# A change to a kernel

A Trainium2 kernel in raw Bass. Each change is traced through the code before it is run; then its result is given, and at the end why.

## The inputs

The reference program's inputs, by name, type and shape:

~~~text
x: float32 [8, 112, 512]
ctx_2048: float32 [8, 375, 512]
L0_xattn_q_w: float32 [512, 512]
L0_xattn_q_b: float32 [512]
L0_xattn_k_w: float32 [512, 512]
L0_xattn_k_b: float32 [512]
L0_xattn_v_w: float32 [512, 512]
L0_xattn_v_b: float32 [512]
L0_xattn_k_img_w: float32 [512, 512]
L0_xattn_k_img_b: float32 [512]
L0_xattn_v_img_w: float32 [512, 512]
L0_xattn_v_img_b: float32 [512]
L0_xattn_o_w: float32 [512, 512]
L0_xattn_o_b: float32 [512]
L0_xattn_norm_q_w: float32 [512]
L0_xattn_norm_k_w: float32 [512]
L0_xattn_norm_k_img_w: float32 [512]
L0_ffn_W1: float32 [8, 512, 1024]
L0_ffn_b1: float32 [8, 1024]
L0_ffn_W2: float32 [8, 1024, 1024]
L0_ffn_b2: float32 [8, 1024]
L0_ffn_W3: float32 [8, 1024, 512]
L0_ffn_b3: float32 [8, 512]
L0_ffn_Wg: float32 [512, 8]
L0_ffn_bg: float32 [8]
~~~

## The kernel

This version passes the check below. Parts that the changes do not touch are left out, as marked.

~~~python
from contextlib import ExitStack
import concourse.bass as bass
from concourse import mybir
F32 = mybir.dt.float32
F32R = mybir.dt.float32r
U32 = mybir.dt.uint32
I32 = mybir.dt.int32
ALU = mybir.AluOpType
ACT = mybir.ActivationFunctionType
AX = mybir.AxisListType
P = 128
B, L, D = 8, 112, 512
NC = D // P
NH, HD = 16, 32
IMG, KEYS = 257, 375
TXT = KEYS - IMG
IMGE = IMG + 1
KT = 3
TAIL = KEYS - 2 * P
KP = KEYS + 1
TOK = L + KEYS
E, H = 8, 1024
T = B * L
BLOCK = 256
MAX_BLOCKS = (2 * T - E) // BLOCK + E
REGION = 9 * P
ROW = 528
FAR = 4096
PIECE = 2048
PIECES = 8
LN_EPS, RMS_EPS = 1e-5, 1e-6
WQ, WKI, WK, WVI, WV, WO = range(6)
V_QB, V_KB, V_KIB, V_VB, V_VIB, V_NQ, V_NK, V_NKI = range(8)
BIG = ("k0", "k1", "kt", "o", "qt", "k2", "k3", "v0", "v1", "v2")
FILL = {0: [("k0", 0, 4)], 1: [("k1", 0, 4)], 2: [("kt", 0, 2)], 3: [("kt", 2, 4)], 4: [("o", 0, 2), ("kx", 0, 1)],
        5: [("o", 2, 3), ("xT", 0, 1), ("o", 3, 4)], 6: [("qt", 0, 2)], 7: [("qt", 2, 4)], 8: [("k2", 0, 4), ("q", 0, 1)], 9: [("k3", 0, 4)],
        10: [("v0", 0, 2)], 11: [("v0", 2, 4), ("ms", 0, 1)], 12: [("v1", 0, 2)], 13: [("rb", 0, 1), ("v1", 2, 4)],
        14: [("v2", 0, 2)], 15: [("v2", 2, 4)]}
EVACUATE_AT = {1: ["k0"], 2: ["k1"], 4: ["kt"], 5: ["xT"], 8: ["qt"], 9: ["k2"], 12: ["v0"], 13: ["rb"], 14: ["v1"]}
CHUNKS = [range(0, 4), range(4, 8)] + [range(8 + 2 * i, 10 + 2 * i) for i in range(4)]
KEYS_AT = {14: (1, 0), 0: (2, -1), 1: (3, -1)}
ORDER = (WKI, WK, WQ, WVI, WV, WO)
WEIGHTS_AT = {2: 2, 7: 3, 11: 4, 15: 5}
KEYS_HIGH_AT = {1: 1, 5: 2, 8: 3}
KEYS_LOW_AT = {2: 1, 6: 2, 10: 3}
SQUARES_AT = {1: "k0", 2: "k1", 5: "kx", 9: "k2", 10: "k3"}
LAG = 2
FIRST, LAST, DONE = 0, B - 1, B
def tile_use(name, b):
    i = BIG.index(name)
    o = BIG.index("o")
    each = len(BIG)
    if b <= FIRST:
        g = (each - 1) * (b - FIRST + 1) + i - (i > o)
    else:
        g = 2 * (each - 1) + each * (min(b, LAST) - 1) + (i if b < LAST else b - LAST)
    return g % 2, g // 2
FULL = -(-T // BLOCK)
PARTS = (slice(0, IMGE), slice(IMG, KEYS))
FILLS = BLOCK // P
def cross_attention_moe(nc, x, ctxT, ctx_last, wT, vecs, o_b, wg, bg, experts, b12, b3, out):
    with ExitStack() as ctx:
        def sb(name, shape, dt=F32):
            return ctx.enter_context(nc.sbuf_tensor(name, shape, dt))
        def psum(name, shape):
            return ctx.enter_context(nc.psum_tensor(name, shape, F32))
        def sem(name):
            return ctx.enter_context(nc.semaphore(name))
        slots_d = nc.dram_tensor("slots_d", (E * REGION, ROW), F32).ap()
        rows_out = out.rearrange("b l d -> (b l) d")
        vlast_d = nc.dram_tensor("vlast_d", (B, D), F32).ap()
# ... lines 72 to 79 left out
        a2 = sb("a2", [P, 2, NC, L], F32R)
# ... lines 81 to 83 left out
        vbias, nq = sb("vbias", [P, NC]), sb("nq", [P, NC])
# ... lines 85 to 98 left out
        def part(n):
            off[0] += n
            return scr[:, off[0] - n:off[0]]
# ... lines 102 to 108 left out
        kH = kq[:, 0:2 * KP].rearrange("p (c k) -> p c k", c=2)
        kL = kq[:, 2 * KP:4 * KP].rearrange("p (c k) -> p c k", c=2)
        qH, qL = (kq[:, 4 * KP + i * NC * L:4 * KP + (i + 1) * NC * L].rearrange("p (c q) -> p c q", c=NC) for i in range(2))
# ... lines 112 to 144 left out
        before = scr[:, 384:384 + 16 * E].rearrange("p (j e) -> p j e", e=E)
# ... lines 146 to 155 left out
        EH = [w2[:, i * PIECE:(i + 1) * PIECE] for i in range(4)]
        EL = [w2[:, (4 + i) * PIECE:(5 + i) * PIECE] for i in range(4)]
# ... lines 158 to 162 left out
        tiles = psum("tiles", [P, 2, 512])
        scores = psum("scores", [P, 4, 512])
        ptb = psum("ptb", [P, 512])
        pvb = psum("pvb", [P, 512])
        hid = [tiles[:, 0, :], tiles[:, 1, :], ptb[:, :], pvb[:, :]]
        xTb = scores[:, 0:2, :]
        yb = scores[:, 2:4, :]
        S = {n: sem(n) for n in (
            "vec_in", "small_in", "aggr", "held", "wh_done", "wl_done", "xl_in", "xlh", "xll", "consts", "zeroed", "zero_stored",
            "vbias_done", "nq_done", "vlast_mm", "vlast_sb", "vlast_out",
            "x_in", "c_in", "ch0_done", "ch1_done", "cl_done", "xr_in", "xr_ob", "ln1_stats", "ln1_mv", "ln1_var", "ln1_rstd", "xn_done",
            "ln2_stats", "ln2_mv", "ln2_var", "ln2_rstd", "xh_done",
            "squares", "xT_mm", "kx_mm", "q_mm", "ms_mm", "rb_mm", "xT_read", "kx_read", "q_read", "ms_read", "rb_read", "sum_a", "sum_b", "r_done", "rms_done", "q_done", "k_done", "qh_done", "ql_done", "kh_done", "kl_done",
            "s_ready", "max_done", "exp_done", "inverted", "normal_img", "normal_txt", "t_ready", "pt_done",
            "pv_ready", "a_done", "ah_done", "al_done", "x1_stored",
            "xg_done", "gate_in", "lg_done", "lg_max", "xt_done", "gate_ready", "g_exp", "g_inv", "g_weights", "g_top", "g_topi", "g_index", "g_sel", "g_mask",
            "g_sofar", "rank_ready", "rank_read", "slot_sum", "slotu_done", "table", "count_ready", "fill_ready", "filled", "slots_done", "b3_in",
            "share_set", "gathered", "row_done", "added",
            "eh_done", "el_done", "y_piece", "hid_ready", "gel_done", "hh_done", "hl_done",
            "xs_in", "xT_ready", "xTh_done", "xTl_done", "y_sb")}
        tile_ready = [sem(f"tile_ready{i}") for i in range(2)]
        tile_free = [sem(f"tile_free{i}") for i in range(2)]
        wraw_in = [sem(f"wraw_in{i}") for i in range(2)]
        raw_in = [sem(f"raw_in{i}") for i in range(4)]
        scattered = [sem(f"scattered{i}") for i in range(2)]
        vrow_in = [sem(f"vrow_in{i}") for i in range(2)]
        def taken(eng, name, b):
            bank, cnt = tile_use(name, b)
            eng.wait_ge(tile_free[bank], cnt + 1)
        block = ctx.enter_context(nc.Block())
        def bodies(body):
            for b in range(-1, DONE + 1):
                body(b, b % 2)
        fixed = lambda b, v: b == v
        has_prep = lambda b: b < LAST
        has_tail = lambda b: b > FIRST
        has_route = lambda b: b > FIRST + 1
        has_heads = lambda b: not (fixed(b, -1) or fixed(b, DONE))
        has = lambda name, b: (has_tail if name == "o" else has_prep)(b)
        c_part = lambda halves: (halves[0], halves[1][:, :, 1:TAIL])
        @block.sync
        def _(sp):
# ... lines 205 to 215 left out
            def next_context(b):
                sp.wait_ge(S["ch0_done"], b + 2)
                sp.wait_ge(S["ch1_done"], b + 2)
                sp.wait_ge(S["cl_done"], 2 * (b + 2))
                sp.dma_start(cr, ctxT[b + 2]).then_inc(S["c_in"], 16)
            def body(b, p):
# ... lines 222 to 237 left out
                if fixed(b, LAST):
                    sp.wait_ge(S["pv_ready"], NC * LAST)
                    sp.wait_ge(S["cl_done"], 2 * B)
                    sp.wait_ge(S["k_done"], NC * B)
# ... lines 242 to 250 left out
            bodies(body)
            sp.wait_ge(S["pv_ready"], NC * B)
            sp.dma_start(raw[3], experts[0, 3]).then_inc(raw_in[3], 16)
            sp.wait_ge(scattered[0], 32 * (B // 2))
# ... lines 255 to 286 left out
        def _(pool):
# ... lines 288 to 300 left out
            def rstd(b_count, mv, ve, rs, tag):
                pool.wait_ge(S[tag + "_mv"], b_count)
                pool.tensor_tensor(ve[0:L, :], mv[0:L, 1:2], lneps[0:L, :], ALU.add).then_inc(S[tag + "_var"], 1)
                pool.wait_ge(S[tag + "_var"], b_count)
                pool.tensor_tensor(rs[0:L, :], ve[0:L, :], mhalf[0:L, 0:1], ALU.pow).then_inc(S[tag + "_rstd"], 1)
            def square(name, b, p):
                if name in ("q", "kx"):
                    pool.wait_ge(S[name + "_read"], b + 2)
                else:
                    taken(pool, name, b)
                if name == "q":
                    to, of = sq[:, :, 0:L], qn[:, 1 - p, :, :]
                elif name == "kx":
                    to, of = sq[:, :, L + IMG:TOK], kn[1 - p][:, :, IMG:KEYS]
                else:
                    c = int(name[1])
                    to, of = sq[:, c, L:L + IMG], kn[1 - p][:, c, 0:IMG]
                pool.tensor_tensor(to, of, of, ALU.mult).then_inc(S["squares"], 1)
            def split_keys(b, p, c):
                pool.wait_ge(S["k_done"], NC * b + c + 1)
                if not (fixed(b, 0) and c < 2):
                    pool.wait_ge(S["s_ready"], NC * b + c - 1)
                pool.tensor_copy(kH[:, c % 2, :], kn[p][:, c, :]).then_inc(S["kh_done"], 1)
            def split_queries(b, p):
                pool.wait_ge(S["q_done"], b + 1)
                if not fixed(b, 0):
                    pool.wait_ge(S["s_ready"], NC * b)
                pool.tensor_copy(qH, qn[:, p, :, :]).then_inc(S["qh_done"], 1)
            def attended_high(b, g):
                pool.wait_ge(S["a_done"], NC * b + g + 1)
                pool.tensor_copy(a2[:, 0, g, :], af[:, :]).then_inc(S["ah_done"], 1)
            def split_ctx_high(n, i):
                pool.wait_ge(S["c_in"], 16 * (n + 1))
                taken(pool, ("v1", "v2")[i], n - 2)
                pool.tensor_copy(c_part(cH)[i], cr[:, :, PARTS[i]]).then_inc(S[("ch0_done", "ch1_done")[i]], 1)
            def fill_overflow():
                pool.wait_ge(S["zeroed"], 3)
                pool.wait_ge(S["fill_ready"], 1)
                for t in range(FILLS):
                    for e in range(E):
                        pool.indirect_dma_start(
                            out=slots_d, out_offset=bass.IndirectOffsetOnAxis(ap=fillu[:, t, e:e + 1], axis=0),
                            in_=rows[:, 0, :], in_offset=None).then_inc(S["filled"], 16)
# ... lines 344 to 362 left out
            def scatter(r):
                pool.wait_ge(S["slotu_done"], r + 1)
                for c in range(2):
                    pool.indirect_dma_start(
                        out=slots_d, out_offset=bass.IndirectOffsetOnAxis(ap=slotu[0:L, r % 2, c:c + 1], axis=0),
                        in_=rows[0:L, r % 2, :], in_offset=None).then_inc(scattered[r % 2], 16)
            def body(b, p):
                if fixed(b, -1):
                    rstd(1, mv1, ve1, rs1, "ln1")
                for h in range(NH):
                    if h == 0 and has_prep(b) and not fixed(b, -1):
                        split_ctx_high(b + 1, 1)
                    if h in KEYS_HIGH_AT and has_heads(b):
                        split_keys(b, p, KEYS_HIGH_AT[h])
                    if h == 1 and has_prep(b) and not fixed(b, -1):
                        pool.wait_ge(S["ms_read"], b + 1)
                    if h in SQUARES_AT and has_prep(b):
                        square(SQUARES_AT[h], b, p)
                    if h == 3 and has_tail(b):
                        attended_high(b - 1, 3)
                        if fixed(b, FIRST + 1):
                            pool.wait_ge(S["small_in"], 64)
                        pool.wait_ge(S["xr_in"], 16 * b)
                        pool.tensor_tensor(xr[0:L, :], xr[0:L, :], obr[0:L, :], ALU.add).then_inc(S["xr_ob"], 1)
                    if h == (8 if fixed(b, DONE) else 4) and has_route(b):
                        if fixed(b, FIRST + 2):
                            pool.wait_ge(S["zero_stored"], 16 * E)
                        scatter(b - 2)
                    if h in (7, 11, 15) and has_heads(b):
                        attended_high(b, (h - 7) // 4)
                    if h == 7 and has_tail(b):
                        rstd(b, mv2, ve2, rs2, "ln2")
                    if h == 9 and has_prep(b):
# ... lines 396 to 422 left out
        def _(act):
            def split_weights(i):
                act.wait_ge(wraw_in[i % 2], 16 * (i // 2 + 1))
                act.activation(wH(ORDER[i]), raw_w[i % 2], ACT.Copy).then_inc(S["wh_done"], 1)
# ... lines 427 to 433 left out
            def evacuate(name, b, p):
                if name == "xT":
                    act.wait_ge(S["xT_mm"], b + 2)
                    act.activation(xs2[:, 0, :, :], pvb[:, 0:NC * L].rearrange("p (c q) -> p c q", c=NC),
                                   ACT.Copy).then_inc(S["xh_done"], 1)
                    return
                if name == "rb":
                    act.wait_ge(S["rb_mm"], b + 2)
                    if not fixed(b, -1):
                        act.wait_ge(S["k_done"], NC * (b + 1))
                    act.activation(rms[:, :], pvb[:, 0:TOK], ACT.Copy).then_inc(S["rb_read"], 1)
                    return
                bank, cnt = tile_use(name, b)
                act.wait_ge(tile_ready[bank], cnt + 1)
                if name in ("v0", "v1", "v2"):
                    t = int(name[1])
                    rows = P if t < 2 else TAIL
                    act.activation(vn[1 - p][0:rows, t, :], tiles[0:rows, bank, :], ACT.Copy).then_inc(tile_free[bank], 1)
                if name in ("qt", "kt"):
                    rows = L if name == "qt" else TXT
                    act.activation(xn[0:rows, :], tiles[0:rows, bank, :], ACT.Copy).then_inc(tile_free[bank], 1)
                if name in ("k0", "k1", "k2", "k3"):
                    c = int(name[1])
                    bias = vec[:, V_KIB, c:c + 1]
                    act.activation(kn[1 - p][:, c, 0:IMG], tiles[:, bank, 0:IMG], ACT.Identity, bias=bias).then_inc(tile_free[bank], 1)
            def weigh(b, p, h):
                s, g = h % 4, (h // 4) % 2
                act.wait_ge(S["max_done"], (NH * b + h) // 2 + 1)
                if not (fixed(b, 0) and h < 4):
                    act.wait_ge(S["t_ready"], NH * b + h - 3)
                act.activation(probs[0:L, s, 0:IMG], scores[0:L, s, 0:IMG], ACT.Exp,
                               bias=nmax[0:L, g, s, 0:1], accum_out=sums[0:L, g, s, 0:1])
                act.activation(probs[0:L, s, IMG:KEYS], scores[0:L, s, IMG:KEYS], ACT.Exp,
                               bias=nmax[0:L, g, s, 1:2], accum_out=sums[0:L, g, s, 1:2]).then_inc(S["exp_done"], 1)
            def normalise(b, h):
                s, g = h % 4, (h // 4) % 2
                act.wait_ge(S["inverted"], NH * b + h + 1)
                act.activation(probs[0:L, s, 0:IMG], probs[0:L, s, 0:IMG], ACT.Copy,
                               scale=rsum[0:L, g, s, 0:1]).then_inc(S["normal_img"], 1)
            def take_transposed(b, h):
                act.wait_ge(S["t_ready"], NH * b + h + 1)
                if not (fixed(b, 0) and h < 8):
                    act.wait_ge(S["pv_ready"], NC * b + h // 4 - 1)
                act.activation(probT[:, h % 8, :, :], ptb[:, 0:KT * L].rearrange("p (t q) -> p t q", t=KT),
                               ACT.Copy).then_inc(S["pt_done"], 1)
            def gate_exp(r):
                act.wait_ge(S["lg_max"], r + 1)
                act.activation(ex[0:L, :], lg[0:L, :], ACT.Exp, bias=lmax[0:L, :], accum_out=gsum[0:L, :]).then_inc(S["g_exp"], 1)
            def convert(use, slot):
                act.wait_ge(raw_in[slot], 16 * (use + 1))
                act.activation(EH[slot], raw[slot], ACT.Copy).then_inc(S["eh_done"], 1)
            def body(b, p):
                for h in range(NH):
                    if fixed(b, -1) and h in WEIGHTS_AT:
                        split_weights(WEIGHTS_AT[h])
                    if h == 10 and has_prep(b):
                        evacuate("k3", b, p)
                    if h % 4 and has_heads(b):
                        weigh(b, p, h)
                    if h == 0 and has_tail(b):
                        normalise(b - 1, NH - 1)
                    if h and has_heads(b):
                        normalise(b, h - 1)
                    if h < LAG:
                        if has_tail(b):
                            take_transposed(b - 1, NH - LAG + h)
                    elif has_heads(b):
                        take_transposed(b, h - LAG)
                    if h == 0 and has_heads(b):
                        evacuate("v2", b - 1, 1 - p)
                    for name in EVACUATE_AT.get(h, ()):
                        if has_prep(b):
                            evacuate(name, b, p)
                    if h == 12 and has_tail(b):
                        act.wait_ge(S["gate_in"], b)
                        act.activation(xt, pvb[:, 0:NC * L].rearrange("p (c q) -> p c q", c=NC), ACT.Copy).then_inc(S["xt_done"], 1)
                    if h % 4 == 0 and has_heads(b):
                        weigh(b, p, h)
                    if h == 0 and has_route(b):
                        gate_exp(b - 2)
                    if fixed(b, DONE) and h == 3:
                        for pc in range(3):
                            convert(0, pc)
                    if fixed(b, -1) and h == 15:
                        act.wait_ge(S["vlast_mm"], 1)
                        act.activation(vlast, pvb[0:B, :], ACT.Copy).then_inc(S["vlast_sb"], 1)
                        act.wait_ge(S["vbias_done"], 1)
            bodies(body)
            gate_exp(LAST)
            def split_input(j):
                act.wait_ge(S["xT_ready"], j + 1)
                act.activation(xTH, xTb[:, :, :].rearrange("p b (c n) -> p (b c) n", n=BLOCK), ACT.Copy).then_inc(S["xTh_done"], 1)
# ... lines 526 to 550 left out
        def _(dve):
# ... lines 552 to 561 left out
            dve.wait_ge(S["vec_in"], 16)
            dve.tensor_scalar(nq[:, :], vec[:, V_NQ, :], float(HD) ** -0.5, None, ALU.mult).then_inc(S["nq_done"], 1)
            dve.tensor_tensor(vbias[:, :], vec[:, V_VB, :], vec[:, V_VIB, :], ALU.add).then_inc(S["vbias_done"], 1)
            def split_ctx_low(n, i):
                dve.wait_ge(S[("ch0_done", "ch1_done")[i]], n)
                dve.tensor_tensor(c_part(cL)[i], cr[:, :, PARTS[i]], c_part(cH)[i].bitcast(F32), ALU.subtract).then_inc(S["cl_done"], 1)
            def ln_stats(count, src, st, mv, tag):
                dve.bn_stats(st[0:L, :], src[0:L, :]).then_inc(S[tag + "_stats"], 1)
                dve.wait_ge(S[tag + "_stats"], count)
                dve.sem_inc(S["aggr"], 1)
                dve.bn_aggr(mv[0:L, :], st[0:L, :]).then_inc(S[tag + "_mv"], 1)
            def ln_apply(count, dst, src, mv, rs, tag, done):
                dve.wait_ge(S[tag + "_rstd"], count)
                dve.tensor_scalar(dst, src[0:L, :], mv[0:L, 0:1], rs[0:L, 0:1], ALU.subtract, ALU.mult).then_inc(S[done], 1)
            def split_weights(i):
                dve.wait_ge(S["wh_done"], i + 1)
                dve.tensor_tensor(wL(ORDER[i]), raw_w[i % 2], wH(ORDER[i]).bitcast(F32), ALU.subtract).then_inc(S["wl_done"], 1)
# ... lines 579 to 587 left out
            def normalise_keys(p, c):
                k = kn[p][:, c, :]
                dve.scalar_tensor_tensor(k[:, 0:IMG], k[:, 0:IMG], vec[:, V_NKI, c:c + 1], rms[:, L:L + IMG], ALU.mult, ALU.mult)
                dve.scalar_tensor_tensor(k[:, IMG:KEYS], k[:, IMG:KEYS], vec[:, V_NK, c:c + 1], rms[:, L + IMG:TOK],
                                         ALU.mult, ALU.mult).then_inc(S["k_done"], 1)
            def take_o(b):
                bank, cnt = tile_use("o", b)
                if not fixed(b, FIRST + 1):
                    dve.wait_ge(S["x1_stored"], 16 * (b - 1))
                dve.wait_ge(tile_ready[bank], cnt + 1)
                dve.wait_ge(S["xr_ob"], b)
                dve.tensor_tensor(x1[0:L, :], tiles[0:L, bank, :], xr[0:L, :], ALU.add).then_inc(tile_free[bank], 1)
            def take_x(b):
                dve.wait_ge(S["xh_done"], b + 2)
                dve.tensor_tensor(xs2[:, 1, :, :], pvb[:, 0:NC * L].rearrange("p (c q) -> p c q", c=NC),
                                  xs2[:, 0, :, :].bitcast(F32), ALU.subtract).then_inc(S["xT_read"], 1)
            def take_q(b, p):
                dve.wait_ge(S["q_mm"], b + 2)
                dve.tensor_tensor(qn[:, 1 - p, :, :], pvb[:, 0:NC * L].rearrange("p (c q) -> p c q", c=NC),
                                  vec[:, V_QB, :].unsqueeze(2).to_broadcast([P, NC, L]), ALU.add).then_inc(S["q_read"], 1)
            def take_kx(b, p):
                dve.wait_ge(S["kx_mm"], b + 2)
                dve.tensor_tensor(kn[1 - p][:, :, IMG:KEYS], pvb[:, 0:NC * TXT].rearrange("p (c k) -> p c k", c=NC),
                                  vec[:, V_KB, :].unsqueeze(2).to_broadcast([P, NC, TXT]), ALU.add).then_inc(S["kx_read"], 1)
            def take_ms(b):
                dve.wait_ge(S["ms_mm"], b + 2)
                dve.tensor_scalar(msb[:, :], pvb[:, 0:4], 1.0 / D, RMS_EPS, ALU.mult, ALU.add).then_inc(S["ms_read"], 1)
            def normalise_queries(b, p):
                dve.wait_ge(S["rb_read"], b + 2)
                for c in range(NC):
                    q = qn[:, 1 - p, c, :]
                    last = dve.scalar_tensor_tensor(q, q, nq[:, c:c + 1], rms[:, 0:L], ALU.mult, ALU.mult)
                last.then_inc(S["q_done"], 1)
            def add_squares(b, i):
                dve.wait_ge(S["squares"], (NC + 2) * (b + 2) - 1 + i)
                dve.tensor_tensor(sq[:, i, :], sq[:, i, :], sq[:, i + 2, :], ALU.add).then_inc(S["sum_a"], 1)
            def add_sums(b):
                dve.wait_ge(S["sum_a"], 2 * (b + 2))
                dve.tensor_tensor(sq[:, 0, :], sq[:, 0, :], sq[:, 1, :], ALU.add).then_inc(S["sum_b"], 1)
            def split_keys_low(b, p, c):
                dve.wait_ge(S["kh_done"], NC * b + c + 1)
                dve.tensor_tensor(kL[:, c % 2, :], kn[p][:, c, :], kH[:, c % 2, :].bitcast(F32), ALU.subtract).then_inc(S["kl_done"], 1)
            def split_queries_low(b, p):
                dve.wait_ge(S["qh_done"], b + 1)
                dve.tensor_tensor(qL, qn[:, p, :, :], qH.bitcast(F32), ALU.subtract).then_inc(S["ql_done"], 1)
            def maxima(b, g, i):
                dve.wait_ge(S["s_ready"], NC * b + g + 1)
                of = nmax[0:L, g % 2, 2 * i:2 * i + 2, :]
                dve.tensor_reduce(of[:, :, 0], scores[0:L, 2 * i:2 * i + 2, 0:IMG], AX.X, ALU.max, negate=True)
                dve.tensor_reduce(of[:, :, 1], scores[0:L, 2 * i:2 * i + 2, IMG:KEYS], AX.X, ALU.max, negate=True).then_inc(S["max_done"], 1)
            def invert_sums(b, h):
                dve.wait_ge(S["exp_done"], NH * b + h + 1)
                s, g = h % 4, (h // 4) % 2
                dve.reciprocal(rsum[0:L, g, s, :], sums[0:L, g, s, :]).then_inc(S["inverted"], 1)
                dve.wait_ge(S["inverted"], NH * b + h + 1)
                dve.tensor_scalar(probs[0:L, s, IMG:KEYS], probs[0:L, s, IMG:KEYS], rsum[0:L, g, s, 1:2], None,
                                  ALU.mult).then_inc(S["normal_txt"], 1)
            def attended(b, g):
                dve.wait_ge(S["pv_ready"], NC * b + g + 1)
                dve.tensor_scalar(af[:, :], pvb[:, 0:L], vbias[:, g:g + 1], None, ALU.add).then_inc(S["a_done"], 1)
            def attended_low(b, g):
                dve.wait_ge(S["ah_done"], NC * b + g + 1)
                dve.tensor_tensor(a2[:, 1, g, :], af[:, :], a2[:, 0, g, :].bitcast(F32), ALU.subtract).then_inc(S["al_done"], 1)
            def convert(q, slot):
                dve.wait_ge(S["eh_done"], q + 1)
                dve.tensor_tensor(EL[slot], raw[slot], EH[slot].bitcast(F32), ALU.subtract).then_inc(S["el_done"], 1)
            bc = lambda ap, shape: ap.to_broadcast(shape)
            def gate_weights(r):
                dve.wait_ge(S["g_exp"], r + 1)
                dve.reciprocal(grec[0:L, :], gsum[0:L, :]).then_inc(S["g_inv"], 1)
                dve.tensor_copy(rows[0:L, r % 2, D:D + 1].bitcast(U32), ids[0:L, r:r + 1])
                dve.wait_ge(S["g_inv"], r + 1)
                dve.tensor_scalar(weights_of(r % 2), ex[0:L, :], grec[0:L, 0:1], None, ALU.mult).then_inc(S["g_weights"], 1)
                dve.wait_ge(S["g_weights"], r + 1)
                dve.max(top[0:L, :], weights_of(r % 2)).then_inc(S["g_top"], 1)
            def gate_choice(r):
                dve.wait_ge(S["g_top"], r + 1)
                dve.max_index(topi[0:L, :], top[0:L, :], weights_of(r % 2)).then_inc(S["g_topi"], 1)
                dve.wait_ge(S["g_topi"], r + 1)
                dve.tensor_copy(tif[0:L, :], topi[0:L, 0:2]).then_inc(S["g_index"], 1)
                dve.wait_ge(S["g_index"], r + 1)
                dve.tensor_tensor(sel[0:L], bc(tif[0:L, :].unsqueeze(2), [L, 2, E]), bc(iota[0:L, 0:E].unsqueeze(1), [L, 2, E]),
                                  ALU.is_equal).then_inc(S["g_sel"], 1)
                dve.wait_ge(S["g_sel"], r + 1)
                dve.tensor_tensor(msk[0:L, :], sel[0:L, 0, :], sel[0:L, 1, :], ALU.add).then_inc(S["g_mask"], 1)
            def gate_slots(r):
                dve.wait_ge(S["rank_ready"], r + 1)
                dve.tensor_tensor(pick[0:L], bc(pvb[0:L, 0:E].unsqueeze(1), [L, 2, E]), sel[0:L], ALU.mult).then_inc(S["rank_read"], 1)
                dve.tensor_tensor(sofar[0:L, :], sofar[0:L, :], msk[0:L, :], ALU.add).then_inc(S["g_sofar"], 1)
                dve.wait_ge(S["rank_read"], r + 1)
                dve.tensor_reduce(slotf[0:L, :], pick[0:L], AX.X, ALU.add).then_inc(S["slot_sum"], 1)
                dve.wait_ge(S["slot_sum"], r + 1)
                dve.tensor_copy(slotu[0:L, r % 2, :], slotf[0:L, :]).then_inc(S["slotu_done"], 1)
            def table_constants():
                number8 = iota[:, 0:E]
                dve.tensor_tensor(notbelow, bc(number8.unsqueeze(2), [P, E, E]), bc(number8.unsqueeze(1), [P, E, E]), ALU.is_ge)
                dve.tensor_scalar(blocks, iota[:, 0:16], float(BLOCK), None, ALU.mult)
                dve.tensor_scalar(places, iota[:, 0:FILLS], float(P), pidx[:, 0:1], ALU.mult, ALU.add)
                for k in range(FULL):
                    last = dve.tensor_scalar(steps_at[:, :, k], number8, float(REGION), float(k * BLOCK), ALU.mult, ALU.add)
                last.then_inc(S["table"], 1)
            def body(b, p):
                for h in range(NH):
                    if fixed(b, -1) and h in WEIGHTS_AT:
                        split_weights(WEIGHTS_AT[h])
                    if fixed(b, -1) and h == 15:
                        dve.wait_ge(S["wl_done"], 6)
                        dve.memset(probs[:, :, KEYS:KT * P], 0.0)
                    if h == 0 and has_tail(b):
                        invert_sums(b - 1, NH - 1)
                    if h and has_heads(b):
                        invert_sums(b, h - 1)
                    if h % 4 == 0 and has_heads(b):
                        maxima(b, h // 4, 0)
                        maxima(b, h // 4, 1)
                    if h == 14 and has_prep(b):
                        split_queries_low(b + 1, 1 - p)
                        split_keys_low(b + 1, 1 - p, 0)
                    if h in KEYS_LOW_AT and has_heads(b):
                        split_keys_low(b, p, KEYS_LOW_AT[h])
                    if h == 10 and has_prep(b):
                        add_squares(b, 0)
                        add_squares(b, 1)
                    if h in (6, 10, 14) and has_heads(b):
                        attended(b, (h - 6) // 4)
                    if h == 10 and has_prep(b):
                        add_sums(b)
                    if h in (7, 11, 15) and has_heads(b):
                        attended_low(b, (h - 7) // 4)
                    if h in KEYS_AT and (has_prep if h > 1 else has_heads)(b):
                        c, step = KEYS_AT[h]
                        normalise_keys(p if step else 1 - p, c)
                    if h == 2 and has_tail(b):
                        attended(b - 1, 3)
                    if h == 3 and has_tail(b):
                        attended_low(b - 1, 3)
                    if h == 1 and has_prep(b) and not fixed(b, -1):
                        split_ctx_low(b + 2, 1)
                    if h == 5 and has_prep(b):
                        take_kx(b, p)
                        take_x(b)
                    if h == 6 and has_tail(b):
                        take_o(b)
                        dve.wait_ge(tile_free[tile_use("o", b)[0]], tile_use("o", b)[1] + 1)
                        ln_stats(b, x1, st2, mv2, "ln2")
                    if h == 9 and has_prep(b):
                        take_q(b, p)
                    if h == 8 and has_tail(b):
                        if b > 2:
                            dve.wait_ge(scattered[1 - p], 32 * ((b - 1) // 2))
                        ln_apply(b, rows[0:L, 1 - p, 0:D], x1, mv2, rs2, "ln2", "xg_done")
                    if h == 11 and has_prep(b):
                        take_ms(b)
                    if h == 12 and has_prep(b + 1):
                        dve.wait_ge(S["x_in"], 16 * (b + 3))
                        ln_stats(b + 3, xb, st1, mv1, "ln1")
                    if h == 13 and has_prep(b):
                        normalise_queries(b, p)
                        normalise_keys(1 - p, 0)
                    if h == 15 and has_tail(b):
                        dve.wait_ge(S["gate_ready"], b)
                        dve.tensor_tensor(lg[0:L, :], pvb[0:L, 0:E], bgr[0:L, :], ALU.add).then_inc(S["lg_done"], 1)
                        dve.wait_ge(S["lg_done"], b)
                        dve.tensor_reduce(lmax[0:L, :], lg[0:L, :], AX.X, ALU.max, negate=True).then_inc(S["lg_max"], 1)
                    if h == 15 and has_prep(b + 1):
                        ln_apply(b + 3, xb[0:L, :], xb, mv1, rs1, "ln1", "xn_done")
                        split_ctx_low(b + 3, 0)
                    if h == (4 if fixed(b, DONE) else 1) and has_route(b):
                        gate_weights(b - 2)
                    if h == (4 if fixed(b, DONE) else 2) and has_route(b):
                        gate_choice(b - 2)
                    if h == (7 if fixed(b, DONE) else 3) and has_route(b):
                        gate_slots(b - 2)
                    if h == 12 and fixed(b, DONE):
                        table_constants()
                    if fixed(b, DONE) and h == 9:
                        convert(0, 0)
                    if h == 0 and fixed(b, FIRST):
                        dve.wait_ge(S["small_in"], 64)
                        dve.wait_ge(S["zero_stored"], 16 * E)
            bodies(body)
            gate_weights(LAST)
            gate_choice(LAST)
            gate_slots(LAST)
            steps = [1]
            def after(ins):
                steps[0] += 1
                ins.then_inc(S["table"], 1)
                dve.wait_ge(S["table"], steps[0])
# ... lines 777 to 796 left out
            def split_input(j):
                dve.wait_ge(S["xTh_done"], j + 1)
                dve.tensor_tensor(xTL, xTb[:, :, :].rearrange("p b (c n) -> p (b c) n", n=BLOCK), xTH.bitcast(F32), ALU.subtract).then_inc(S["xTl_done"], 1)
# ... lines 800 to 832 left out
        def _(pe):
            def three(out, wh, wl, xh, xl, start, stop):
                pe.matmul(out, wh, xh, start=start, stop=False)
                pe.matmul(out, wh, xl, start=False, stop=False)
                return pe.matmul(out, wl, xh, start=False, stop=stop)
            def stage(name, lo, hi, b, p):
                n = b + 1
                if name in ("xT", "kx", "q"):
# ... lines 841 to 843 left out
                    else:
# ... lines 845 to 847 left out
                        if has_heads(b):
                            pe.wait_ge(S["a_done"], NC * b + (name == "q"))
                        if name == "q":
                            pe.wait_ge(S["xT_read"], b + 2)
                    src, rows = {"xT": (xb, L), "q": (xn, L), "kx": (xn, TXT)}[name]
                    for c in range(NC):
                        mm = pe.transpose(pvb[:, c * rows:(c + 1) * rows], src[0:rows, c * P:(c + 1) * P], ident[0:rows, 0:rows])
                    mm.then_inc(S[name + "_mm"], 1)
                    return
                if name == "ms":
                    pe.wait_ge(S["sum_b"], n + 1)
                    pe.wait_ge(S["q_read"], b + 2)
                    if has_heads(b):
                        pe.wait_ge(S["a_done"], NC * b + 2)
                    for t in range(4):
                        mm = pe.matmul(pvb[:, t:t + 1], ssum[:, t * P:(t + 1) * P], ones[:, 0:1], start=True, stop=True)
                    mm.then_inc(S["ms_mm"], 1)
                    return
                if name == "rb":
# ... lines 867 to 869 left out
                    for t in range(4):
                        mm = pe.transpose(pvb[:, t * P:(t + 1) * P], rr[:, t:t + 1].to_broadcast([P, P]), ident[:, :])
                    mm.then_inc(S["rb_mm"], 1)
                    return
                bank, cnt = tile_use(name, b)
# ... lines 875 to 900 left out
                elif name[0] == "v":
# ... lines 902 to 904 left out
                    for c in range(lo, hi):
                        ch, cl = (v[1][:, c, :] if t == 2 else v[0][:, c, t * P:(t + 1) * P] for v in (cH, cL))
                        pe.matmul(tile[0:rows, :], ch, wh[:, c, :], start=(c == 0), stop=False)
                        pe.matmul(tile[0:rows, :], ch, wl[:, c, :], start=False, stop=False)
                        mm = pe.matmul(tile[0:rows, :], cl, wh[:, c, :], start=False, stop=(c == NC - 1))
                elif name == "o":
                    wh, wl = wv(WO)
                    for c in range(lo, hi):
                        pe.wait_ge(S["al_done"], NC * (b - 1) + c + 1)
                        pe.matmul(tile[0:L, :], a2[:, 0, c, :], wh[:, c, :], start=(c == 0), stop=False)
                        pe.matmul(tile[0:L, :], a2[:, 0, c, :], wl[:, c, :], start=False, stop=False)
                        mm = pe.matmul(tile[0:L, :], a2[:, 1, c, :], wh[:, c, :], start=False, stop=(c == NC - 1))
                if hi == NC:
                    mm.then_inc(tile_ready[bank], 1)
            def score(b, p, g):
                pe.wait_ge(S["ql_done"], b + 1)
                pe.wait_ge(S["kl_done"], NC * b + g + 1)
                if not (fixed(b, 0) and g == 0):
                    pe.wait_ge(S["exp_done"], NH * b + 4 * g)
                for n, (q, k) in enumerate(((qH, kH), (qH, kL), (qL, kH))):
                    for i in range(4):
                        of = slice(HD * i, HD * i + HD)
                        mm = pe.matmul(scores[0:L, i, 0:KP], q[of, g, :], k[of, g % 2, :], start=(n == 0), stop=(n == 2))
                mm.then_inc(S["s_ready"], 1)
            def transpose(b, h):
                pe.wait_ge(S["normal_img"], NH * b + h + 1)
                pe.wait_ge(S["normal_txt"], NH * b + h + 1)
                if not (fixed(b, 0) and h < 1):
                    pe.wait_ge(S["pt_done"], NH * b + h)
                for t in range(KT):
                    mm = pe.transpose(ptb[:, t * L:(t + 1) * L], probs[0:L, h % 4, t * P:(t + 1) * P], ident[0:L, 0:L])
                mm.then_inc(S["t_ready"], 1)
            def attend(b, p, g):
                pe.wait_ge(S["pt_done"], NH * b + 4 * g + 4)
                if g == 0:
                    pe.wait_ge(vrow_in[p], 16 * (b // 2 + 1))
                if not (fixed(b, 0) and g == 0):
                    pe.wait_ge(S["a_done"], NC * b + g)
                if g < 3 and has_prep(b):
                    pe.wait_ge(S[("xT_read", "q_read", "rb_read")[g]], b + 2)
                if g == 0 and has_route(b) and not has_prep(b):
                    pe.wait_ge(S["rank_read"], b - 1)
                if g == 3 and has_tail(b):
                    pe.wait_ge(S["lg_done"], b)
                if g == 2 and has_tail(b):
                    pe.wait_ge(S["xt_done"], b)
                for t, rows in enumerate((P, P, TAIL)):
                    for i in range(4):
                        h = 4 * g + i
                        mm = pe.matmul(pvb[HD * i:HD * i + HD, 0:L], vn[p][0:rows, t, HD * h:HD * h + HD],
                                       probT[0:rows, h % 8, t, :], start=(t == 0), stop=(t == KT - 1))
                mm.then_inc(S["pv_ready"], 1)
            def rank(r):
                pe.wait_ge(S["g_mask"], r + 1)
                if r:
                    pe.wait_ge(S["g_sofar"], r)
                pe.matmul(pvb[0:L, 0:E], upper[0:L, 0:L], msk[0:L, :], start=True, stop=False)
                pe.matmul(pvb[0:L, 0:E], ones[0:L, 0:L], sofar[0:L, :], start=False, stop=True).then_inc(S["rank_ready"], 1)
            def body(b, p):
                if fixed(b, -1):
                    pe.wait_ge(S["nq_done"], 3)
                    pe.wait_ge(S["wl_done"], 1)
                for h in range(NH):
                    if h % 4 == 0 and has_heads(b):
                        score(b, p, h // 4)
                    if h < LAG:
                        if has_tail(b):
                            transpose(b - 1, NH - LAG + h)
                    elif has_heads(b):
                        transpose(b, h - LAG)
                    if h == 2 and has_tail(b):
                        attend(b - 1, 1 - p, 3)
                    if h in (6, 10, 14) and has_heads(b):
                        attend(b, p, (h - 6) // 4)
                    if h == 12 and has_tail(b):
                        pe.wait_ge(S["xg_done"], b)
                        pe.wait_ge(S["a_done"], NC * b + 2 * has_heads(b))
                        if has_prep(b):
                            pe.wait_ge(S["ms_read"], b + 2)
                        if fixed(b, DONE):
                            pe.wait_ge(S["rank_read"], b - 1)
                        for c in range(NC):
                            mm = pe.transpose(pvb[:, c * L:(c + 1) * L], rows[0:L, 1 - p, c * P:(c + 1) * P], ident[0:L, 0:L])
                        mm.then_inc(S["gate_in"], 1)
                    if h == 15 and has_tail(b):
                        pe.wait_ge(S["xt_done"], b)
                        pe.wait_ge(S["a_done"], NC * b + 3 * has_heads(b))
                        for c in range(NC):
                            mm = pe.matmul(pvb[0:L, 0:E], xt[:, c, :], wgs[:, c, :], start=(c == 0), stop=(c == NC - 1))
                        mm.then_inc(S["gate_ready"], 1)
                    if h == (6 if fixed(b, DONE) else 3) and has_route(b):
                        pe.wait_ge(S["a_done"], NC * b)
                        rank(b - 2)
                    for name, lo, hi in FILL[h]:
                        if has(name, b):
                            if fixed(b, -1) and lo == 0 and name in ("kt", "qt", "v0", "v2"):
                                pe.wait_ge(S["wl_done"], 2 + ("kt", "qt", "v0", "v2").index(name))
                            stage(name, lo, hi, b, p)
                    if h == 0 and fixed(b, FIRST):
                        pe.wait_ge(S["small_in"], 64)
                    if h == 5 and fixed(b, FIRST):
                        pe.wait_ge(S["wl_done"], 6)
                if fixed(b, -1):
                    pe.wait_ge(S["xll"], 1)
                    pe.wait_ge(S["rb_read"], 1)
                    wh, wl = wv(WVI)
                    for c in range(NC):
                        pe.matmul(pvb[0:B, :], xl2[:, 0, c, :], wh[:, c, :], start=(c == 0), stop=False)
                        pe.matmul(pvb[0:B, :], xl2[:, 0, c, :], wl[:, c, :], start=False, stop=False)
                        mm = pe.matmul(pvb[0:B, :], xl2[:, 1, c, :], wh[:, c, :], start=False, stop=(c == NC - 1))
                    mm.then_inc(S["vlast_mm"], 1)
                    pe.wait_ge(S["vlast_sb"], 1)
            bodies(body)
            pe.wait_ge(S["lg_done"], B)
            rank(LAST)
            pe.wait_ge(S["g_sofar"], B)
            pe.matmul(ptb[:, 0:E], ones[0:L, :], sofar[0:L, :], start=True, stop=True).then_inc(S["count_ready"], 1)
            pe.wait_ge(S["slots_done"], 1)
            def turn(j):
                pe.wait_ge(S["xs_in"], 16 * (j + 1))
                pe.wait_ge(S["xTl_done"], j)
                for c in range(NC):
                    for t in range(2):
                        mm = pe.transpose(xTb[:, c // 2, (c % 2) * BLOCK + t * P:(c % 2) * BLOCK + (t + 1) * P],
                                          xs[:, t, c * P:(c + 1) * P], ident[:, :])
                mm.then_inc(S["xT_ready"], 1)
            turn(0)
            used = pe.value_load(ebi[0:1, MAX_BLOCKS + 1:MAX_BLOCKS + 2], min_val=1, max_val=MAX_BLOCKS)
            with pe.Fori(0, MAX_BLOCKS) as j:
                with pe.If(j < used):
                    pe.wait_ge(S["xTl_done"], j + 1)
                    for pc in range(PIECES):
                        pe.wait_ge(S["el_done"], PIECES * j + pc + 1)
                        slot = pc % 4
                        if pc < 6:
# ... lines 1040 to 1043 left out
                            for i in range(per):
                                m = 4 * pc + i if pc < 2 else 8 + 2 * (pc - 2) + i
                                pe.wait_ge(S["gel_done"], 16 * j + m + 1)
                                for c in range(K):
                                    if pc == 2 and i == 0:
                                        pe.wait_ge(S["hl_done"], 16 * j + c + 5)
                                    mm = three(hid[m % 4][:, 0:BLOCK], wh[:, c, i * P:(i + 1) * P], wl[:, c, i * P:(i + 1) * P],
                                               vh[:, c, :], vl[:, c, :], c == 0, c == K - 1)
                                mm.then_inc(S["hid_ready"], 1)
                        else:
                            if pc == 6:
# ... lines 1055 to 1057 left out
                            for i in range(4):
                                f = 4 * (pc - 6) + i
                                pe.wait_ge(S["hl_done"], 16 * j + 8 + f + 5)
                                for t in range(2):
# ... lines 1062 to 1064 left out
                                    mm = pe.matmul(yb[:, t, :], h_lo, wh[:, i, :], start=False, stop=(f == 7))
                            mm.then_inc(S["y_piece"], 1)
def kernel(**inputs):
    import numpy as _np
# ... lines 1069 to 1073 left out
    def col(v):
        return v.reshape(NC, P).T
    def wt(w):
        return w.T.reshape(NC, P, D).transpose(1, 0, 2).reshape(P, NC * D)
# ... lines 1078 to 1098 left out
    for i, v in enumerate(ins):
        v = _np.ascontiguousarray(v)
        arrays[f"in_{i}_dram"] = v
        args.append(nc.dram_tensor(f"in_{i}_dram", v.shape, _mybir.dt.from_np(v.dtype), kind="ExternalInput").ap())
    args.append(nc.dram_tensor("out_0_dram", (B, L, D), _mybir.dt.float32, kind="ExternalOutput").ap())
# ... lines 1104 to 1107 left out
~~~

## The check

Each version is built for the chip and then run in the instruction-level simulator with its race detector on. The run must end, and the outputs must be finite and agree with the reference within bounds. A version can fail by a data race, a semaphore race, a deadlock, NaN or inf, wrong values, a read of memory that it has not written, or a refusal by the build. The simulator fills memory that was never written with NaN and refuses most reads of bytes that still belong to an earlier tile.

## Change 1, to the kernel above

~~~diff
--- before.py
+++ after.py
@@ -46,6 +46,7 @@
 SQUARES_AT = {1: "k0", 2: "k1", 5: "kx", 9: "k2", 10: "k3"}
 LAG = 2
 FIRST, LAST, DONE = 0, B - 1, B
+LOGITS_AT = lambda b: 13 if b == LAST else 15
 def tile_use(name, b):
     i = BIG.index(name)
     o = BIG.index("o")
@@ -173,7 +174,7 @@
             "x_in", "c_in", "ch0_done", "ch1_done", "cl_done", "xr_in", "xr_ob", "ln1_stats", "ln1_mv", "ln1_var", "ln1_rstd", "xn_done",
             "ln2_stats", "ln2_mv", "ln2_var", "ln2_rstd", "xh_done",
             "squares", "xT_mm", "kx_mm", "q_mm", "ms_mm", "rb_mm", "xT_read", "kx_read", "q_read", "ms_read", "rb_read", "sum_a", "sum_b", "r_done", "rms_done", "q_done", "k_done", "qh_done", "ql_done", "kh_done", "kl_done",
-            "s_ready", "max_done", "exp_done", "inverted", "normal_img", "normal_txt", "t_ready", "pt_done",
+            "pair_ready", "s_ready", "max_done", "exp_done", "inverted", "normal_img", "normal_txt", "t_ready", "pt_done",
             "pv_ready", "a_done", "ah_done", "al_done", "x1_stored",
             "xg_done", "gate_in", "lg_done", "lg_max", "xt_done", "gate_ready", "g_exp", "g_inv", "g_weights", "g_top", "g_topi", "g_index", "g_sel", "g_mask",
             "g_sofar", "rank_ready", "rank_read", "slot_sum", "slotu_done", "table", "count_ready", "fill_ready", "filled", "slots_done", "b3_in",
@@ -378,8 +379,9 @@
                         pool.wait_ge(S["ms_read"], b + 1)
                     if h in SQUARES_AT and has_prep(b):
                         square(SQUARES_AT[h], b, p)
-                    if h == 3 and has_tail(b):
+                    if h == 3 and has_tail(b) and not fixed(b, DONE):
                         attended_high(b - 1, 3)
+                    if h == (0 if fixed(b, DONE) else 3) and has_tail(b):
                         if fixed(b, FIRST + 1):
                             pool.wait_ge(S["small_in"], 64)
                         pool.wait_ge(S["xr_in"], 16 * b)
@@ -488,7 +490,7 @@
                         split_weights(WEIGHTS_AT[h])
                     if h == 10 and has_prep(b):
                         evacuate("k3", b, p)
-                    if h % 4 and has_heads(b):
+                    if (h if fixed(b, LAST) else h % 4) and has_heads(b):
                         weigh(b, p, h)
                     if h == 0 and has_tail(b):
                         normalise(b - 1, NH - 1)
@@ -504,10 +506,13 @@
                     for name in EVACUATE_AT.get(h, ()):
                         if has_prep(b):
                             evacuate(name, b, p)
+                    if h == 2 and fixed(b, DONE):
+                        act.wait_ge(S["pv_ready"], NC * B)
+                        act.activation(a2[:, 0, 3, :], pvb[:, 0:L], ACT.Identity, bias=vbias[:, 3:4]).then_inc(S["ah_done"], 1)
                     if h == 12 and has_tail(b):
                         act.wait_ge(S["gate_in"], b)
                         act.activation(xt, pvb[:, 0:NC * L].rearrange("p (c q) -> p c q", c=NC), ACT.Copy).then_inc(S["xt_done"], 1)
-                    if h % 4 == 0 and has_heads(b):
+                    if (h == 0 if fixed(b, LAST) else h % 4 == 0) and has_heads(b):
                         weigh(b, p, h)
                     if h == 0 and has_route(b):
                         gate_exp(b - 2)
@@ -631,7 +636,10 @@
                 dve.wait_ge(S["qh_done"], b + 1)
                 dve.tensor_tensor(qL, qn[:, p, :, :], qH.bitcast(F32), ALU.subtract).then_inc(S["ql_done"], 1)
             def maxima(b, g, i):
-                dve.wait_ge(S["s_ready"], NC * b + g + 1)
+                if fixed(b, LAST) and g and i == 0:
+                    dve.wait_ge(S["pair_ready"], g)
+                else:
+                    dve.wait_ge(S["s_ready"], NC * b + g + 1)
                 of = nmax[0:L, g % 2, 2 * i:2 * i + 2, :]
                 dve.tensor_reduce(of[:, :, 0], scores[0:L, 2 * i:2 * i + 2, 0:IMG], AX.X, ALU.max, negate=True)
                 dve.tensor_reduce(of[:, :, 1], scores[0:L, 2 * i:2 * i + 2, IMG:KEYS], AX.X, ALU.max, negate=True).then_inc(S["max_done"], 1)
@@ -698,8 +706,11 @@
                     if h and has_heads(b):
                         invert_sums(b, h - 1)
                     if h % 4 == 0 and has_heads(b):
-                        maxima(b, h // 4, 0)
+                        if not (fixed(b, LAST) and h):
+                            maxima(b, h // 4, 0)
                         maxima(b, h // 4, 1)
+                    if fixed(b, LAST) and h % 4 == 3 and h < NH - 1:
+                        maxima(b, (h + 1) // 4, 0)
                     if h == 14 and has_prep(b):
                         split_queries_low(b + 1, 1 - p)
                         split_keys_low(b + 1, 1 - p, 0)
@@ -744,7 +755,7 @@
                     if h == 13 and has_prep(b):
                         normalise_queries(b, p)
                         normalise_keys(1 - p, 0)
-                    if h == 15 and has_tail(b):
+                    if h == LOGITS_AT(b) and has_tail(b):
                         dve.wait_ge(S["gate_ready"], b)
                         dve.tensor_tensor(lg[0:L, :], pvb[0:L, 0:E], bgr[0:L, :], ALU.add).then_inc(S["lg_done"], 1)
                         dve.wait_ge(S["lg_done"], b)
@@ -926,6 +937,14 @@
                         of = slice(HD * i, HD * i + HD)
                         mm = pe.matmul(scores[0:L, i, 0:KP], q[of, g, :], k[of, g % 2, :], start=(n == 0), stop=(n == 2))
                 mm.then_inc(S["s_ready"], 1)
+            def score_pair(b, p, g, i):
+                pe.wait_ge(S["kl_done"], NC * b + g + 1)
+                pe.wait_ge(S["exp_done"], NH * b + 4 * g - 2 + 2 * i)
+                for n, (q, k) in enumerate(((qH, kH), (qH, kL), (qL, kH))):
+                    for s in (2 * i, 2 * i + 1):
+                        of = slice(HD * s, HD * s + HD)
+                        mm = pe.matmul(scores[0:L, s, 0:KP], q[of, g, :], k[of, g % 2, :], start=(n == 0), stop=(n == 2))
+                mm.then_inc(S["s_ready"] if i else S["pair_ready"], 1)
             def transpose(b, h):
                 pe.wait_ge(S["normal_img"], NH * b + h + 1)
                 pe.wait_ge(S["normal_txt"], NH * b + h + 1)
@@ -944,7 +963,7 @@
                     pe.wait_ge(S[("xT_read", "q_read", "rb_read")[g]], b + 2)
                 if g == 0 and has_route(b) and not has_prep(b):
                     pe.wait_ge(S["rank_read"], b - 1)
-                if g == 3 and has_tail(b):
+                if g == (2 if fixed(b, LAST) else 3) and has_tail(b):
                     pe.wait_ge(S["lg_done"], b)
                 if g == 2 and has_tail(b):
                     pe.wait_ge(S["xt_done"], b)
@@ -966,12 +985,17 @@
                     pe.wait_ge(S["wl_done"], 1)
                 for h in range(NH):
                     if h % 4 == 0 and has_heads(b):
-                        score(b, p, h // 4)
+                        if fixed(b, LAST) and h:
+                            score_pair(b, p, h // 4, 1)
+                        else:
+                            score(b, p, h // 4)
                     if h < LAG:
                         if has_tail(b):
                             transpose(b - 1, NH - LAG + h)
                     elif has_heads(b):
                         transpose(b, h - LAG)
+                    if fixed(b, LAST) and h % 4 == 3 and h < NH - 1:
+                        score_pair(b, p, (h + 1) // 4, 0)
                     if h == 2 and has_tail(b):
                         attend(b - 1, 1 - p, 3)
                     if h in (6, 10, 14) and has_heads(b):
@@ -982,21 +1006,26 @@
                         if has_prep(b):
                             pe.wait_ge(S["ms_read"], b + 2)
                         if fixed(b, DONE):
+                            pe.wait_ge(S["ah_done"], NC * b)
                             pe.wait_ge(S["rank_read"], b - 1)
                         for c in range(NC):
                             mm = pe.transpose(pvb[:, c * L:(c + 1) * L], rows[0:L, 1 - p, c * P:(c + 1) * P], ident[0:L, 0:L])
                         mm.then_inc(S["gate_in"], 1)
-                    if h == 15 and has_tail(b):
+                    if h == LOGITS_AT(b) and has_tail(b):
                         pe.wait_ge(S["xt_done"], b)
-                        pe.wait_ge(S["a_done"], NC * b + 3 * has_heads(b))
+                        pe.wait_ge(S["a_done"], NC * b + (2 if fixed(b, LAST) else 3) * has_heads(b))
                         for c in range(NC):
                             mm = pe.matmul(pvb[0:L, 0:E], xt[:, c, :], wgs[:, c, :], start=(c == 0), stop=(c == NC - 1))
                         mm.then_inc(S["gate_ready"], 1)
                     if h == (6 if fixed(b, DONE) else 3) and has_route(b):
                         pe.wait_ge(S["a_done"], NC * b)
+                        if fixed(b, DONE):
+                            pe.wait_ge(S["ah_done"], NC * b)
                         rank(b - 2)
+                    if fixed(b, DONE) and h == 0:
+                        stage("o", 0, 3, b, p)
                     for name, lo, hi in FILL[h]:
-                        if has(name, b):
+                        if has(name, b) and not (fixed(b, DONE) and hi < NC):
                             if fixed(b, -1) and lo == 0 and name in ("kt", "qt", "v0", "v2"):
                                 pe.wait_ge(S["wl_done"], 2 + ("kt", "qt", "v0", "v2").index(name))
                             stage(name, lo, hi, b, p)
~~~

### Trace

1. Hunks in order.
 - `LOGITS_AT` is 13 for b=7, else 15.
 - `S` gains `pair_ready`.
 - Pool skips `attended_high(7, 3)` at DONE (b=8) and runs the `xr` add at h=0 there.
 - ACT at b=7 calls `weigh` early for h=4, 8, 12.
 - ACT at DONE, h=2, writes `a2[:, 0, 3, :]` from `pvb` and increments `ah_done`.
 - DVE `maxima` at b=7 waits on `pair_ready` for i=0, g≥1, and those calls move to h=3, 7, 11.
 - DVE logits move to `LOGITS_AT`.
 - PE gains `score_pair` (scores banks 0-1 or 2-3); the `lg_done` wait moves to g=2 at b=7; the logits matmul moves and waits for one fewer `a_done`.
 - PE at DONE waits for `ah_done` 32 before `rank` and before the transposes at h=12, and issues `stage("o", 0, 3)` at h=0.

2. Do the score pairs deadlock? At b=7, h=3, `score_pair(7,1,0)` waits `kl_done` 28+1+1=30, made by `split_keys_low(7,1)` at DVE h=2, and `exp_done` 112+4-2=114, meaning heads 0 and 1, weighed at h=0 and 1. DVE `maxima(1,0)` at h=3 waits `pair_ready` 1 and brings `max_done` from 58 to 59. ACT `weigh(7,4)` waits (112+4)//2+1=59 and `t_ready` 113 (head 0). At h=4 pair 1 waits `exp_done` 116 (head 3, ACT h=3). The middle trip g=2 waits 118 then 120, with `kl_done` 31 from h=6. The last, g=3, waits 122 then 124, with `kl_done` 32 from h=10. No cycle appears.

3. Can a pair overwrite what is still read? Pair 0 writes banks 0 and 1 once both their exponentials ended; ACT may then be reading banks 2 or 3, which are other banks. `nmax[0:L, g % 2, ...]` is reused by g=2 only after heads 4 and 5 were weighed, past heads 0 and 1 on in-order ACT. `kH[:, c % 2]` reuse waits `s_ready`, which only pair 1 increments, and pair 0 precedes it on PE, whose matmuls the Trainium skill says complete in program order. `ql_done` was met by `score(7, p, 0)`. This closes.

4. Logits at b=7, h=13: are `pvb` users ordered? PE waits `xt_done` 7 (ACT h=12) and `a_done` 28+2=30 (`attended(7,1)`, DVE h=10). Attend g=2 comes at h=14 and now waits `lg_done` 7, incremented by DVE at h=13. `attended(7,2)` on DVE is at h=14, after the logits. No circular wait, and attend g=3 follows g=2 on PE.

5. `o` at DONE: `stage("o", 0, 3)` waits `al_done` 29, 30, 31, made by the b=7 tail on DVE h=7, 11, 15. The skipped pieces are (0,2) and (2,3); (3,4) remains at h=5, so every chunk is issued once and `tile_ready` is incremented once. The interior of `stage` is partly left out. The `xr` add at h=0 still waits `xr_in` 128; the sync lines that make it are left out.

6. ACT's new write at DONE: `a2[:, 0, 3, :]` from `pvb[:, 0:L]` with `vbias[:, 3:4]`. Operands are legal: PSUM read, SBUF fp32r write, per-partition bias; `vbias_done` was waited for by ACT at b=-1. Is the old `a2` reader finished? The previous `o` chunk 3 is on PE at b=7, h=5, ahead of `attend(7, ..., 3)`, whose `pv_ready` 32 ACT waits for. That closes. `ah_done` stood at 31 from Pool (g=2 of b=7 at h=15), and DVE's later increments chain only after it through `al_done`; is Pool's 31st ordered before ACT's? Attend g=3 waits `a_done` 31 only, not `ah_done`. But ACT adds one regardless of order and every waiter wants 32, so both must have landed; the value itself is sound.

7. Who else reads `pvb` then? DVE at DONE, h=2, still runs `attended(7, 3)`: `dve.wait_ge(S["pv_ready"], NC * b + g + 1)`, 28+3+1=32, then `dve.tensor_scalar(af[:, :], pvb[:, 0:L], ...)`. ACT waits `pv_ready` `NC * B`=32. One PE increment releases both, and no line orders them. The Trainium skill's PSUM page counts ScalarE read against VectorE read on one bank and quadrant as a collision. Both cover all 128 partitions, so all four quadrants clash unless one engine happens to be late. Other visible pairs are serialised: `take_x` waits `xh_done` after ACT's copy of the same bank.

8. Is `af` ready for `attended_low(7, 3)`? Its only wait is `dve.wait_ge(S["ah_done"], NC * b + g + 1)`, 32. Before, the 32nd increment came from Pool's `attended_high`, which had waited `a_done` 32, so the `af` write was finished. Now it comes from ACT, which waited only `pv_ready`. DVE's h=2 issues `attended` and h=3 issues `attended_low`; in DONE the gate work sits at h=4 and 7, so no engine instruction lies between. `attended_low` reads `af[:, :]` with nothing waiting on `a_done`.

9. Does DVE queue order cover that? The Trainium skill's VectorE page says the automatic DRAIN after each op does not make a same-engine read-after-write safe and that AWS's compiler treats one as needing a semaphore. The kernel waits on its own increments elsewhere, as in `invert_sums` with `inverted` and `gate_weights` with `g_inv`. Here that wait was carried by the removed Pool step and is lost. ACT's increment may come before or after the `af` write; either way it orders nothing about it.

10. Remaining places: PE `rank` at h=6 and the transposes at h=12 wait both `a_done` 32 and `ah_done` 32 before overwriting `pvb`, so later writers are ordered after both readers.

11. Ranking: the early phases and b=7 trace clean. At DONE two faults appear, the unordered ACT and DVE reads of the `pvb` bank and the unguarded `af` read in `attended_low(7, 3)`. The latter is missing on every schedule, and both are data races. No deadlock or build refusal was found before them, so the forecast is a data race.

Verdict before the run: it fails with a data race (chance of passing: 8 in 100).

### Result

The version failed with a data race.

~~~text
PsumBankConflict: PSUM bank conflict (core 0): Activation READ(pvb) and the earlier DVE READ(pvb) both use PSUM bank 7, partitions 0-31, and nothing orders them: the earlier instruction is DVE instruction #811 and engine Activation is only synchronized with DVE instructions through #810.
Prior Instruction I-4563 : DVE TensorScalarPtr wait:S[pv_ready]>=32 out=[dt.float32@af_set:[[112, 128], [1, 112]]] in=[dt.float32@pvb_set:[[512, 128], [1, 112]], dt.float32@vbias_set+3:[[4, 128], [1, 1]]] op0=AluOpType.add reverse0=False op1=AluOpType.bypass reverse1=False apply_transpose=False is_tensor_scalar_addr=False is_scalar_tensor_tensor=False is_tensor_tensor_scan=False negate_second_output=False  update:S[a_done]++1
Current Instruction I-2807 : ACT Activation wait:S[pv_ready]>=32 out=[dt.float32r@a2_set+336:[[896, 128], [1, 112]]] in=[dt.float32@pvb_set:[[512, 128], [1, 112]], dt.float32@vbias_set+3:[[4, 128], [1, 1]], 1, 0] func=ActivationFunctionType.Identity  update:S[ah_done]++1
~~~

## Trying a fix

Step 7 found the reported pair: DVE's `attended(7, 3)` and ACT's new copy both read `pvb` after `pv_ready` 32, without mutual order. Step 8's `af` read has the same root. Waiting for `a_done` 32 before ACT's copy supplies both orders, as `ah_done` 32 then follows the `af` write.

~~~diff
--- before.py
+++ after.py
@@ -508,5 +508,5 @@
                             evacuate(name, b, p)
                     if h == 2 and fixed(b, DONE):
-                        act.wait_ge(S["pv_ready"], NC * B)
+                        act.wait_ge(S["a_done"], NC * B)
                         act.activation(a2[:, 0, 3, :], pvb[:, 0:L], ACT.Identity, bias=vbias[:, 3:4]).then_inc(S["ah_done"], 1)
                     if h == 12 and has_tail(b):
~~~

ACT now reads `pvb` after DVE's read completes, and `attended_low(7, 3)` gets a completed `af` through `ah_done`. No cycle is added: `attended(7, 3)` needs PE's attend, whose last `pt_done` comes from ACT at h=1, before the new wait. Counts stay at 32, and the earlier `ah_done` 31 wait on DVE precedes its 32nd `a_done`. The risk left is a hidden fault in the left-out `stage` or sync lines. Chance of passing: 86 in 100.

The patched version passed the check.

The pass confirms that `a_done` 32 orders the two `pvb` reads and adds no deadlock. The unguarded `af` read, never reported, was not tested alone. It is a cure; the patched version was not run on a chip. ACT's direct copy stays but gives up its overlap with DVE's read. Another place, not run: DVE waits for `ah_done` 32 before `attended(7, 3)`, with its own `a_done` wait before `attended_low(7, 3)`.

## Why change 1 failed

The deciding rule is that two engines may not use one PSUM bank and quadrant at once, reads included; it comes from the Trainium skill's PSUM page. Before the change DVE was the only reader of that result, and Pool copied `af` from SBUF.

On a chip overlapping reads would do harm: that page measured ScalarE-read with VectorE-read raising `PSUM_COLLISION`, with readers mostly getting wrong data. A shared release makes overlap likely here (not run).

The trace in hindsight. The forecast was right, and step 7 decided it. Step 6 has two false statements. "Attend g=3 waits `a_done` 31 only": it also waits `pt_done` 112+12+4=128, and PE has by then passed `stage("o", 0, 3)` with its `al_done` 31 wait, which needs `ah_done` 31 from Pool. "every waiter wants 32": `attended_low(7, 2)` wants 31. That PE order already kept ACT's increment behind Pool's 31st in the failing version. In step 3, "which only pair 1 increments" holds for g≥1 only: `score(7, p, 0)` makes the `s_ready` 29 that `split_keys` waits for at c=2; the step's conclusion stands.

Steps 8 and 9 name a second fault, the unguarded `af` read. No message reports it, so the runs neither confirm nor refute it; the patched version lacks it by the code. Step 5 leaves `xr_in` and part of `stage` open, on left-out lines; the pass shows no fault there in the simulator.

To carry over. When a change gives a second engine a direct read of a PSUM result, check that a wait orders it against the other engine's access to that bank and quadrant, since ScalarE and VectorE reads collide there too. Two waits for the same semaphore value, as here, order nothing between the readers. Also check what the removed copy's semaphore wait had been carrying for its later waiters, here the `af` write.
